# A change to a kernel

A Trainium2 kernel in Tile for eight cores. Each change is traced through the code before it is run; then its result is given, and at the end why.

## The inputs

From the reference program:

~~~python
kernel_name = 'mk_xattn_ffn_d1_seqx_r4_a1f975'
~~~

The reference program's inputs, by name, type and shape, before any split over the cores:

~~~text
x: bfloat16 [4, 512, 512]
ctx_1024: bfloat16 [4, 512, 256]
L0_xattn_Wq: bfloat16 [512, 512]
L0_xattn_bq: bfloat16 [512]
L0_xattn_Wk: bfloat16 [256, 512]
L0_xattn_bk: bfloat16 [512]
L0_xattn_Wv: bfloat16 [256, 512]
L0_xattn_bv: bfloat16 [512]
L0_xattn_Wkv_dca: bfloat16 [256, 1024]
L0_xattn_bkv_dca: bfloat16 [1024]
L0_xattn_qn_w: bfloat16 [32]
L0_xattn_qn_b: bfloat16 [32]
L0_xattn_kn_w: bfloat16 [32]
L0_xattn_kn_b: bfloat16 [32]
L0_xattn_kn_dca_w: bfloat16 [32]
L0_xattn_kn_dca_b: bfloat16 [32]
L0_xattn_Wo: bfloat16 [512, 512]
L0_xattn_bo: bfloat16 [512]
L0_ffn_gate_w: bfloat16 [64, 512]
L0_ffn_w_gate: bfloat16 [64, 352, 512]
L0_ffn_w_up: bfloat16 [64, 352, 512]
L0_ffn_w_down: bfloat16 [64, 512, 352]
L0_ffn_sh_gate: bfloat16 [704, 512]
L0_ffn_sh_up: bfloat16 [704, 512]
L0_ffn_sh_down: bfloat16 [512, 704]
~~~

## The kernel

This version passes the check below. Parts that the changes do not touch are left out, as marked.

~~~python
from contextlib import ExitStack
import concourse.bass as bass
from concourse import mybir
from concourse.masks import make_identity
BF = mybir.dt.bfloat16
F32 = mybir.dt.float32
I32 = mybir.dt.int32
ALU = mybir.AluOpType
ACTF = mybir.ActivationFunctionType
AX = mybir.AxisListType
RG = [list(range(8))]
CORES = ("core_a", "core_b", "hbm")
D, H, HD, NK, NDCA = 512, 16, 32, 496, 16
NE, F, CAP, FS = 8, 352, 384, 704
NT = 16
FT = [(0, 128), (128, 128), (256, 96)]
ST = [(i * 128, min(128, FS - i * 128)) for i in range(6)]
DUMMY = 2048
def input_shard_spec():
    return {
        "x": (("core_a", "core_b"), "hbm", None),
        "ctx_1024": (("core_a", "core_b"), None, None),
        "L0_ffn_w_gate": (CORES, None, None),
        "L0_ffn_w_up": (CORES, None, None),
        "L0_ffn_w_down": (CORES, None, None),
    }
def kernel(tc, ins, outs):
    nc = tc.nc
    out = outs[0]
    V, S, G, PE = nc.vector, nc.scalar, nc.gpsimd, nc.tensor
    A = {k.replace("L0_xattn_", "").replace("L0_ffn_", ""): v for k, v in ins.items()}
    ydram = nc.dram_tensor("ydram", [2048 + CAP, D], BF, kind="Internal")
    xall = nc.dram_tensor("xall", [2048, D], BF, kind="Internal")
    with ExitStack() as es:
        cst = es.enter_context(tc.sbuf_pool(name="cst", bufs=1))
        wts = es.enter_context(tc.sbuf_pool(name="wts", bufs=1))
        ptr = es.enter_context(tc.psum_pool(name="ptr", bufs=2))
        S.preload_act_table_set("natural_log_exp_and_others")
        pid = V.partition_id()
        p1 = es.enter_context(ExitStack())
        stg = p1.enter_context(tc.sbuf_pool(name="stg", bufs=4))
        at = p1.enter_context(tc.sbuf_pool(name="at", bufs=1))
        tmp = p1.enter_context(tc.sbuf_pool(name="tmp", bufs=2))
        pb = p1.enter_context(tc.psum_pool(name="pb", bufs=2))
        cb = at.tile([128, 4, 256], BF, name="cb")
        nc.sync.dma_start(out=cb[:], in_=A["ctx_1024"][0, :, :].rearrange("(a p) d -> p a d", p=128))
        xb = at.tile([128, 2, D], BF, name="xb")
        nc.sync.dma_start(out=xb[:], in_=A["x"][0, :, :].rearrange("(a p) d -> p a d", p=128))
        wkv = at.tile([128, 2, 2, D], BF, name="wkv")
        nc.scalar.dma_start(out=wkv[:, :, 0, :], in_=A["Wk"][:, :].rearrange("(a p) d -> p a d", p=128))
        nc.scalar.dma_start(out=wkv[:, :, 1, :], in_=A["Wv"][:, :].rearrange("(a p) d -> p a d", p=128))
        wq = at.tile([128, 4, D], BF, name="wq")
        nc.sync.dma_start(out=wq[:], in_=A["Wq"][:, :].rearrange("(a p) d -> p a d", p=128))
        aff0 = at.tile([6, 32], BF, name="aff0")
        for i, nm in enumerate(("qn_w", "qn_b", "kn_w", "kn_b", "kn_dca_w", "kn_dca_b")):
            nc.scalar.dma_start(out=aff0[i:i + 1, :], in_=A[nm][:].unsqueeze(0))
        wdc = at.tile([128, 2, 1024], BF, name="wdc")
        nc.scalar.dma_start(out=wdc[:], in_=A["Wkv_dca"][:, :].rearrange("(a p) d -> p a d", p=128))
        ident = cst.tile([128, 128], BF, name="ident")
        make_identity(nc, ident[:])
        brow = at.tile([1, 3072], BF, name="brow")
        for nm, o, n in (("bk", 512, 512), ("bv", 1024, 512), ("bq", 0, 512), ("bkv_dca", 1536, 1024), ("bo", 2560, 512)):
            nc.gpsimd.dma_start(out=brow[:, o:o + n], in_=A[nm][:].unsqueeze(0))
        ones = cst.tile([128, 128], BF, name="ones")
        V.memset(ones[:], 1.0)
        onesr = at.tile([1, 512], BF, name="onesr")
        V.memset(onesr[:], 1.0)
        epsc = cst.tile([128, 2], F32, name="epsc")
        V.memset(epsc[:, 0:1], 1e-5)
        V.memset(epsc[:, 1:2], 1e-6)
        hmn = at.tile([128, 128], BF, name="hmn")
        V.memset(hmn[:], 0.0)
        for r in range(4):
            V.memset(hmn[32 * r:32 * r + 32, 32 * r:32 * r + 32], 1.0 / HD)
        selj = cst.tile([16, 8, 16], BF, name="selj")
        G.memset(selj[:], 1.0)
        G.affine_select(out=selj[:], in_=selj[:], compare_op=ALU.is_equal, fill=0.0, base=0, pattern=[[0, 8], [1, 16]], channel_multiplier=-1)
        bmask = cst.tile([128, 8, 32], BF, name="bmask")
        G.memset(bmask[:], 1.0)
        G.affine_select(out=bmask[:], in_=bmask[:], compare_op=ALU.is_ge, fill=0.0, base=0, pattern=[[-16, 8], [0, 32]], channel_multiplier=1)
        G.affine_select(out=bmask[:], in_=bmask[:], compare_op=ALU.is_ge, fill=0.0, base=15, pattern=[[16, 8], [0, 32]], channel_multiplier=-1)
        dve_only = [False]
        def evac(o, i, k):
            if dve_only[0] or k % 3 < 2:
                V.tensor_copy(o, i)
            else:
                S.copy(o, i)
        cnt = [0]
        def next_evac(o, i):
            evac(o, i, cnt[0])
            cnt[0] += 1
        wgT = wts.tile([128, 4, NE * F], BF, name="wgT")
        wuT = wts.tile([128, 4, NE * F], BF, name="wuT")
        wdT = wts.tile([128, NE, 3, D], BF, name="wdT")
        shT = wts.tile([128, 2, 4, FS], BF, name="shT")
        sdT = wts.tile([128, 6, D], BF, name="sdT")
        def weight_units():
            for i, nm in enumerate(("sh_gate", "sh_up")):
                t = stg.tile([128, 6, D], BF, name="sg")
                nc.sync.dma_start(out=t[:, 0:5, :], in_=A[nm][0:640, :].rearrange("(a p) d -> p a d", p=128))
                nc.sync.dma_start(out=t[:64, 5, :], in_=A[nm][640:704, :])
                for f2 in range(3):
                    n = 256 if f2 < 2 else 192
                    ps = ptr.tile([128, 4, 256], BF, name="tr")
# ... lines 105 to 111 left out
            t = stg.tile([128, 4, FS], BF, name="sg")
            nc.sync.dma_start(out=t[:], in_=A["sh_down"][:, :].rearrange("(a p) f -> p a f", p=128))
            for f2 in range(3):
                ps = ptr.tile([128, 2, 512], BF, name="tr")
# ... lines 116 to 127 left out
            for c in range(4):
                t0, t1 = (0, 6, 12, 18, 22)[c], (0, 6, 12, 18, 22)[c + 1]
                for nm, dst in (("w_gate", wgT), ("w_up", wuT)):
                    t = stg.tile([128, 6, D], BF, name="sg")
                    src = A[nm][:, :, :].flatten_outer_dims()
                    nc.sync.dma_start(out=t[:, 0:t1 - t0, :], in_=src[t0 * 128:t1 * 128, :].rearrange("(a p) d -> p a d", p=128))
                    for tp in range(t0, t1, 2):
                        ps = ptr.tile([128, 4, 256], BF, name="tr")
# ... lines 136 to 140 left out
                t = stg.tile([128, 2, 4, F], BF, name="sg")
                src = A["w_down"][:, :, :].flatten_outer_dims()
                nc.sync.dma_start(out=t[:].rearrange("p e a f -> p (e a) f"), in_=src[c * 1024:(c + 1) * 1024, :].rearrange("(a p) f -> p a f", p=128))
                for e2 in range(2):
                    e = c * 2 + e2
                    ps = ptr.tile([128, 2, 512], BF, name="tr")
# ... lines 147 to 151 left out
                ps = ptr.tile([128, 2, 512], BF, name="tr")
# ... lines 153 to 157 left out
        units = weight_units()
        def pump(n=1):
            for _ in range(n):
                if next(units, "end") == "end":
                    return
        def row_norm(dst, src, eps, f32dst=None):
            st = tmp.tile([128, 2, 6], F32, name="st")
            mv = tmp.tile([128, 2, 2], F32, name="mv")
            for a in range(2):
                V.bn_stats(st[:, a, :], src[:, a, :])
                V.bn_aggr(mv[:, a, :], st[:, a, :])
            rs = tmp.tile([128, 2], F32, name="rs")
            ve = tmp.tile([128, 2], F32, name="ve")
            S.activation(ve[:], mv[:, :, 1], ACTF.Ln, bias=epsc[:, 0:1])
            S.activation(rs[:], ve[:], ACTF.Exp, scale=-0.5)
            for a in range(2):
                V.tensor_scalar(dst[:, a, :], src[:, a, :], mv[:, a, 0:1], rs[:, a:a + 1], ALU.subtract, ALU.mult)
        def transpose_rows(dst, src, k0=0):
            ps = ptr.tile([128, 4, 256], BF, name="tr")
            for a in range(2):
                for k in range(4):
                    PE.transpose(ps[:, k, a * 128:(a + 1) * 128], src[:, a, k * 128:(k + 1) * 128], ident[:])
            evac(dst[:], ps[:], k0)
        def centre(dst, src, groups, eng):
            sm = tmp.tile([src.shape[0], groups], F32, name="csm")
            mn = tmp.tile([src.shape[0], groups], F32, name="cmn")
            V.reduce_sum(sm[:], src, AX.X)
            V.tensor_scalar_mul(mn[:], sm[:], 1.0 / HD)
            m = mn[:]
            if len(src.shape) == 4:
                m = m.rearrange("p (a h) -> p a h", a=src.shape[1]).unsqueeze(3)
            else:
                m = m.unsqueeze(2)
            eng.tensor_tensor(dst, src, m.to_broadcast(list(src.shape)), ALU.subtract)
        cT = at.tile([128, 2, 512], BF, name="cT")
        psc = ptr.tile([128, 2, 512], BF, name="tr")
        for a in range(4):
            for k in range(2):
                PE.transpose(psc[:, k, a * 128:(a + 1) * 128], cb[:, a, k * 128:(k + 1) * 128], ident[:])
        V.tensor_copy(cT[:], psc[:])
        wkv5 = wkv[:].rearrange("p a f (h t d) -> p a (f h) t d", t=2, d=HD)
        wk3 = wkv[:].rearrange("p a f (h t d) -> p (a f h) t d", t=2, d=HD)[:, :, 0, :]
        wkc = at.tile([128, 2, H, HD], BF, name="wkc")
        centre(wkc[:].rearrange("p a h d -> p (a h) d"), wk3, 32, V)
        bkv5 = brow[:, 512:1536].rearrange("o (h t d) -> o h t d", t=2, d=HD)
        bkc = at.tile([1, H, HD], BF, name="bkc")
        centre(bkc[:], bkv5[:, :, 0, :], 16, V)
        xa = at.tile([128, 2, D], BF, name="xa")
        row_norm(xa, xb, 1e-5)
        xaT = at.tile([128, 4, 256], BF, name="xaT")
        transpose_rows(xaT, xa)
        wqc = wq
        centre(wqc[:].rearrange("p a (h d) -> p (a h) d", d=HD), wq[:].rearrange("p a (h d) -> p (a h) d", d=HD), 64, G)
        bqc = brow[:, 0:512].rearrange("o (h d) -> o h d", d=HD)
        centre(bqc, bqc, 16, V)
        aff4 = at.tile([6, 4, 32], BF, name="aff4")
        V.tensor_copy(aff4[:], aff0[:].unsqueeze(1).to_broadcast([6, 4, 32]))
        psa = ptr.tile([128, 6], BF, name="tr")
        PE.transpose(psa[:], aff4[:].rearrange("p a b -> p (a b)"), ident[:6, :6])
        aff = at.tile([128, 6], F32, name="aff")
        V.tensor_copy(aff[:], psa[:])
        sc = float(HD) ** -0.5
        V.tensor_scalar_mul(aff[:, 0:2], aff[:, 0:2], sc)
        vsb = at.tile([128, 4, H, HD + 1], BF, name="vsb")
        G.memset(vsb[:, :, :, HD:HD + 1], 1.0)
        kT = at.tile([128, 4, 512], BF, name="kT")
        G.memset(kT[:, :, NK:512], 0.0)
        qT = at.tile([128, 4, 256], BF, name="qT")
        def head_norm(dst, ps, pv, n, ac):
            sq = tmp.tile([128, 512], BF, name="hsq")
            S.square(sq[:, :n], ps)
            PE.matmul(pv, hmn[:], sq[:, :n], start=True, stop=True)
            rs = tmp.tile([128, 512], F32, name="hrs")
            S.activation(rs[:, :n], pv, ACTF.Ln, bias=epsc[:, 1:2])
            S.activation(rs[:, :n], rs[:, :n], ACTF.Exp, scale=-0.5)
            kn = tmp.tile([128, 512], BF, name="hkn")
            V.scalar_tensor_tensor(kn[:, :n], ps, aff[:, ac:ac + 1], rs[:, :n], ALU.mult, ALU.mult)
            return kn
        for b in range(4):
            ps = pb.tile([128, 2, 512], F32, name="big")
            for k in range(2):
                PE.matmul(ps[:, 0, :], wkc[:, k, 4 * b:4 * b + 4, :], cT[:, k, :], start=(k == 0), stop=False)
            PE.matmul(ps[:, 0, :], bkc[:, 4 * b:4 * b + 4, :], onesr[:], start=False, stop=True)
            kn = head_norm(None, ps[:, 0, :], ps[:, 1, :], 512, 2)
            V.tensor_scalar(kT[:, b, 0:NK], kn[:, 0:NK], aff[:, 3:4], None, ALU.add)
            pump(1)
        for b2 in range(2):
            ps = pb.tile([128, 2, 512], F32, name="big")
            for j in range(2):
                b = b2 * 2 + j
                o = ps[:, 0, j * 256:(j + 1) * 256]
                for k in range(4):
                    PE.matmul(o, wqc[:, k, b * 128:(b + 1) * 128], xaT[:, k, :], start=(k == 0), stop=False)
                PE.matmul(o, bqc[:, 4 * b:4 * b + 4, :], onesr[:, :256], start=False, stop=True)
            qn = head_norm(None, ps[:, 0, :], ps[:, 1, :], 512, 0)
            V.tensor_scalar(qT[:, 2 * b2:2 * b2 + 2, :], qn[:].rearrange("p (b t) -> p b t", b=2), aff[:, 1:2], None, ALU.add)
            pump(1)
        for kt in range(4):
            np_ = 128 if kt < 3 else NK - 384
            ps = pb.tile([128, 512], F32, name="sm")
            for k in range(2):
                PE.matmul(ps[:np_, :], cT[:, k, kt * 128:kt * 128 + np_], wkv5[:, k, :, 1, :], start=(k == 0), stop=False)
            PE.matmul(ps[:np_, :], ones[0:1, :np_], bkv5[:, :, 1, :], start=False, stop=True)
            S.copy(vsb[:np_, kt, :, 0:HD], ps[:np_, :].rearrange("p (h d) -> p h d", d=HD))
            pump(1)
        sqk = at.tile([128, 4, 512], BF, name="sqk")
        sqq = at.tile([128, 4, 256], BF, name="sqq")
        G.tensor_tensor(sqk[:], kT[:], kT[:], ALU.mult)
        G.tensor_tensor(sqq[:], qT[:], qT[:], ALU.mult)
        pn = pb.tile([128, 96], F32, name="sm")
        hs4 = hmn[:].rearrange("p (r d) -> p r d", d=HD)[:, :, 0]
        for b in range(4):
            for a in range(2):
                PE.matmul(pn[:, (a * 4 + b) * 4:(a * 4 + b) * 4 + 4], sqq[:, b, a * 128:(a + 1) * 128], hs4, start=True, stop=True)
            for kt in range(4):
                PE.matmul(pn[:, 32 + (kt * 4 + b) * 4:36 + (kt * 4 + b) * 4], sqk[:, b, kt * 128:(kt + 1) * 128], hs4, start=True, stop=True)
        mx = tmp.tile([128, 2], BF, name="mx")
        V.reduce_max(mx[:, 0:1], pn[:, 0:32], AX.X)
        V.reduce_max(mx[:, 1:2], pn[:, 32:96], AX.X)
        pmx = ptr.tile([1, 2, 128], BF, name="tr")
        for i in range(2):
            PE.transpose(pmx[:, i, :], mx[:, i:i + 1], ident[:])
        m2 = tmp.tile([1, 2], F32, name="m2")
        V.reduce_max(m2[:], pmx[:], AX.X)
        flag = at.tile([1, 1], I32, name="flag")
        V.tensor_scalar(flag[:], m2[:, 0:1], m2[:, 1:2], 70.0 * 70.0 / 1024.0, ALU.mult, ALU.is_gt)
        wdk = wdc[:, :, 0:512].rearrange("p a (h d) -> p a h d", d=HD)
        centre(wdk, wdk, 32, G)
        wdcc = wdc
        bdc = brow[:, 1536:2048].rearrange("o (h d) -> o h d", d=HD)
        centre(bdc, bdc, 16, V)
        psd = pb.tile([128, 2, 512], F32, name="big")
        for b in range(4):
            for k in range(2):
                PE.matmul(psd[:, 0, b * 16:(b + 1) * 16], wdcc[:, k, b * 128:(b + 1) * 128], cT[:, k, NK:512], start=(k == 0), stop=False)
            PE.matmul(psd[:, 0, b * 16:(b + 1) * 16], bdc[:, 4 * b:4 * b + 4, :], onesr[:, :16], start=False, stop=True)
        kdn = head_norm(None, psd[:, 0, :64], psd[:, 1, :64], 64, 4)
        bdk = at.tile([128, 4, 4, 16], BF, name="bdk")
        G.memset(bdk[:], 0.0)
        for r in range(4):
            V.tensor_scalar(bdk[32 * r:32 * r + 32, :, r, :], kdn[32 * r:32 * r + 32, :64].rearrange("p (b j) -> p b j", j=16), aff[32 * r:32 * r + 32, 5:6], None, ALU.add)
        psv0 = pb.tile([16, 512], F32, name="sm")
        for k in range(2):
            PE.matmul(psv0[:], cT[:, k, NK:512], wdc[:, k, 512:1024], start=(k == 0), stop=False)
        PE.matmul(psv0[:], ones[0:1, :16], brow[:, 2048:2560], start=False, stop=True)
        vd = at.tile([16, 512], BF, name="vd")
        S.copy(vd[:], psv0[:])
        bdv = at.tile([128, 2, 8, HD], BF, name="bdv")
        psv = pb.tile([128, 2, 256], F32, name="sm")
        for hf in range(2):
            PE.matmul(psv[:, hf, :], selj[:].rearrange("j h k -> j (h k)"), vd[:, hf * 256:(hf + 1) * 256], start=True, stop=True)
        for hf in range(2):
            V.tensor_tensor(bdv[:, hf, :, :], psv[:, hf, :].rearrange("p (h d) -> p h d", d=HD), bmask[:], ALU.mult)
        pss = pb.tile([128, 2, 256], F32, name="sm")
        for a in range(2):
            for b in range(4):
                PE.matmul(pss[:, a, b * 64:(b + 1) * 64], qT[:, b, a * 128:(a + 1) * 128], bdk[:, b, :, :], start=True, stop=True)
        sd3 = pss[:].rearrange("p a (h j) -> p (a h) j", j=16)
        md = tmp.tile([128, 32], F32, name="md")
        V.reduce_max(md[:], sd3, AX.X)
        sd = tmp.tile([128, 32, 16], F32, name="hrs")
        V.tensor_tensor(sd[:], sd3, md[:].unsqueeze(2).to_broadcast([128, 32, 16]), ALU.subtract)
        ed = tmp.tile([128, 32, 16], F32, name="hrs")
        S.activation(ed[:], sd[:], ACTF.Exp)
        zd = tmp.tile([128, 32], F32, name="zd")
        V.reduce_sum(zd[:], ed[:], AX.X)
        rd = tmp.tile([128, 32], F32, name="rd")
        V.reciprocal(rd[:], zd[:])
        pd = tmp.tile([128, 32, 16], BF, name="hkn")
        V.tensor_tensor(pd[:], ed[:], rd[:].unsqueeze(2).to_broadcast([128, 32, 16]), ALU.mult)
        pst = ptr.tile([128, 4, 128], BF, name="tr")
        pdT = at.tile([128, 4, 128], BF, name="pdT")
        for g in range(4):
            PE.transpose(pst[:, g, :], pd[:, g * 8:(g + 1) * 8, :], ident[:])
        V.tensor_copy(pdT[:], pst[:])
        cxd = at.tile([128, 2, 512], F32, name="cxd")
        psx = pb.tile([128, 2, 512], F32, name="big")
        for a in range(2):
            for hf in range(2):
                PE.matmul(psx[:, a, hf * 256:(hf + 1) * 256], pdT[:, a * 2 + hf, :], bdv[:, hf, :, :], start=True, stop=True)
        S.copy(cxd[:], psx[:])
        utri = cst.tile([128, 128], BF, name="utri")
        G.memset(utri[:], 1.0)
        G.affine_select(out=utri[:], in_=utri[:], compare_op=ALU.is_gt, fill=0.0, base=0, pattern=[[1, 128]], channel_multiplier=-1)
        iot = cst.tile([128, 128], BF, name="iot")
        G.iota(iot[:], pattern=[[1, 128]], base=0, channel_multiplier=0, allow_small_or_imprecise_dtypes=True)
        pcol = cst.tile([128, 1], F32, name="pcol")
        G.iota(pcol[:], pattern=[[0, 1]], base=0, channel_multiplier=1, allow_small_or_imprecise_dtypes=True)
        tcon = cst.tile([128, NT, NE, 3], BF, name="tcon")
        G.iota(tcon[:].rearrange("p t e j -> p t (e j)"), pattern=[[1, NT], [0, NE * 3]], base=1, channel_multiplier=0, allow_small_or_imprecise_dtypes=True)
        dumo = cst.tile([128, 3], F32, name="dumo")
        G.iota(dumo[:], pattern=[[128, 3]], base=DUMMY + 128, channel_multiplier=1, allow_small_or_imprecise_dtypes=True)
        zero = cst.tile([128, 1, D], BF, name="zero")
        G.memset(zero[:], 0.0)
        wo = at.tile([128, 4, D], BF, name="wo")
        nc.sync.dma_start(out=wo[:], in_=A["Wo"][:, :].rearrange("(a p) d -> p a d", p=128))
        gw = at.tile([64, D], BF, name="gw")
        nc.sync.dma_start(out=gw[:], in_=A["gate_w"][:, :])
        ctx = at.tile([128, 2, D], BF, name="wkc")
        dve_only[0] = True
        def pv_head(po, ptl, h):
            for a in range(2):
                for kt in range(4):
                    np_ = 128 if kt < 3 else NK - 384
                    PE.matmul(po[a][:, h % 8, :], ptl[:np_, kt, a * 128:(a + 1) * 128], vsb[:np_, kt, h, :], start=(kt == 0), stop=(kt == 3))
        def finish(po, hh):
            for a in range(2):
                rz = tmp.tile([128, 8], F32, name="rz")
                V.reciprocal(rz[:], po[a][:, :, HD])
                cm = tmp.tile([128, 8, HD], F32, name="cm")
                V.tensor_tensor(cm[:], po[a][:, :, 0:HD], rz[:].unsqueeze(2).to_broadcast([128, 8, HD]), ALU.mult)
                V.tensor_tensor(ctx[:, a, hh * 256:(hh + 1) * 256], cm[:].rearrange("p h d -> p (h d)"), cxd[:, a, hh * 256:(hh + 1) * 256], ALU.add)
        prev = None
        po = None
        for h in range(H):
            ps = pb.tile([128, 4, 256], F32, name="big")
            r = 32 * (h % 4)
            for kt in range(4):
                PE.matmul(ps[:, kt, :], kT[r:r + 32, h // 4, kt * 128:(kt + 1) * 128], qT[r:r + 32, h // 4, :], start=True, stop=True)
            ptl = tmp.tile([128, 4, 256], BF, name="ptl")
            S.activation(ptl[:], ps[:], ACTF.Exp)
            pump(1 + h % 2)
            if prev is not None:
                if prev[1] % 8 == 0:
                    po = [pb.tile([128, 8, HD + 1], F32, name="sm") for _ in range(2)]
# ... lines 383 to 386 left out
        pv_head(po, *prev)
        finish(po, 1)
        dve_only[0] = False
        unsafe = nc.values_load(flag[0:1, 0:1], min_val=0, max_val=1)
        with tc.If(unsafe != 0):
            sel = at.tile([128, 4, 128], BF, name="sel")
            nm = at.tile([128, 2, H], F32, name="nm")
            for a in range(2):
                for hp in range(8):
                    ps = pb.tile([128, 2, 512], F32, name="big")
                    for i in range(2):
                        h = hp * 2 + i
                        r = 32 * (h % 4)
                        PE.matmul(ps[:, i, 0:NK], qT[r:r + 32, h // 4, a * 128:(a + 1) * 128], kT[r:r + 32, h // 4, 0:NK], start=True, stop=True)
                    V.tensor_reduce(nm[:, a, hp * 2:hp * 2 + 2], ps[:, :, 0:NK], AX.X, ALU.max, negate=True)
            nmb = at.tile([128, 2, 4, 32], BF, name="nmb")
            G.memset(nmb[:, :, :, H:32], 0.0)
            for a in range(2):
                V.tensor_copy(nmb[:, a, :, 0:H], nm[:, a, :].unsqueeze(1).to_broadcast([128, 4, H]))
            pst = ptr.tile([128, 256], BF, name="tr")
            for a in range(2):
                PE.transpose(pst[:, a * 128:(a + 1) * 128], nmb[:, a, :, :], ident[:])
            nmT = at.tile([128, 256], BF, name="nmT")
            V.tensor_copy(nmT[:], pst[:])
            for h in range(H):
                if h % 8 == 0:
                    po = [pb.tile([128, 8, HD + 1], F32, name="sm") for _ in range(2)]
                r = 32 * (h % 4)
                if h % 4 == 0:
                    for r2 in range(4):
                        V.tensor_copy(sel[32 * r2:32 * r2 + 32, r2, :], ident[32 * r2:32 * r2 + 32, 32 * r2 + h + r2:32 * r2 + h + r2 + 1].to_broadcast([32, 128]))
                ps = pb.tile([128, 4, 256], F32, name="big")
                for kt in range(4):
                    PE.matmul(ps[:, kt, :], kT[r:r + 32, h // 4, kt * 128:(kt + 1) * 128], qT[r:r + 32, h // 4, :], start=True, stop=False)
                    PE.matmul(ps[:, kt, :], sel[r:r + 32, h % 4, :], nmT[r:r + 32, :], start=False, stop=True)
                ptl = tmp.tile([128, 4, 256], BF, name="ptl")
                S.activation(ptl[:], ps[:], ACTF.Exp)
                pv_head(po, ptl, h)
                if h % 8 == 7:
                    finish(po, h // 8)
        cxT = at.tile([128, 4, 256], BF, name="xaT")
        transpose_rows(cxT, ctx)
        x1 = wts.tile([128, 2, D], F32, name="x1")
        for a in range(2):
            ps = pb.tile([128, 512], F32, name="sm")
            for k in range(4):
                PE.matmul(ps[:], cxT[:, k, a * 128:(a + 1) * 128], wo[:, k, :], start=(k == 0), stop=False)
            PE.matmul(ps[:], ones[0:1, :], brow[:, 2560:3072], start=False, stop=True)
            V.tensor_tensor(x1[:, a, :], ps[:], xb[:, a, :], ALU.add)
        xn = at.tile([128, 2, D], F32, name="wdc")
        row_norm(xn, x1, 1e-5)
        xh = wts.tile([128, 2, D], BF, name="xh")
        V.tensor_copy(xh[:], xn[:])
        xl = at.tile([128, 2, D], BF, name="cb")
        V.tensor_tensor(xl[:], xn[:], xh[:], ALU.subtract)
        xhT = wts.tile([128, 4, 256], BF, name="xhT")
        transpose_rows(xhT, xh)
        xlT = at.tile([128, 4, 256], BF, name="xa")
        transpose_rows(xlT, xl, 3)
        gT = at.tile([128, 4, 64], BF, name="gT")
        pst = ptr.tile([128, 4, 64], BF, name="tr")
        for k in range(4):
            PE.transpose(pst[:, k, :], gw[:, k * 128:(k + 1) * 128], ident[:64, :64])
        V.tensor_copy(gT[:], pst[:])
        w2 = wts.tile([128, 2, 64], BF, name="w2")
        for a in range(2):
            ps = pb.tile([128, 64], F32, name="sm")
# ... lines 454 to 456 left out
            lg = tmp.tile([128, 64], F32, name="lg")
            V.tensor_copy(lg[:], ps[:])
            m8 = tmp.tile([128, 8], F32, name="m8")
            V.max(m8[:], lg[:])
            nmx = tmp.tile([128, 1], F32, name="nmx")
            V.tensor_scalar_mul(nmx[:], m8[:, 0:1], -1.0)
            e = tmp.tile([128, 64], F32, name="e")
            zz = tmp.tile([128, 1], F32, name="zz")
            S.activation(e[:], lg[:], ACTF.Exp, bias=nmx[:], accum_out=zz[:])
            V.tensor_scalar_max(e[:], e[:], 1e-30)
            em = tmp.tile([128, 64], F32, name="em")
            s6 = tmp.tile([128, 1], F32, name="s6")
            V.scalar_tensor_tensor(em[:], lg[:], m8[:, 5:6], e[:], ALU.is_ge, ALU.mult, accum_out=s6[:])
            dn = tmp.tile([128, 1], F32, name="dn")
            V.scalar_tensor_tensor(dn[:], zz[:], 1e-20, s6[:], ALU.mult, ALU.add)
            rn = tmp.tile([128, 1], F32, name="rn")
            V.reciprocal(rn[:], dn[:])
            V.tensor_scalar_mul(w2[:, a, :], em[:], rn[:])
        wall = wts.tile([128, 8, 2, 64], BF, name="wall")
# ... lines 476 to 490 left out
        wc = ls.tile([128, NT, NE], BF, name="wc")
        V.tensor_copy(wc[:], wall[:].rearrange("p r a f -> p (r a) f")[:, :, bass.ds(pid * 8, 8)])
        mk = ls.tile([128, NT, NE], BF, name="mk")
        V.tensor_scalar(mk[:], wc[:], 0.0, None, ALU.is_gt)
        pp = pf.tile([128, NT, NE], F32, name="o")
# ... lines 496 to 499 left out
        pos = ls.tile([128, NT, NE], F32, name="pos")
        V.tensor_copy(pos[:], pp[:])
        vm = ls.tile([128, NT, NE], BF, name="vm")
        V.scalar_tensor_tensor(vm[:], pos[:], float(CAP), mk[:], ALU.is_lt, ALU.mult)
        j1 = ls.tile([128, NT, NE], F32, name="j1")
        V.tensor_scalar(j1[:], pos[:], 128.0, None, ALU.is_ge)
        jf = ls.tile([128, NT, NE], F32, name="jf")
        V.scalar_tensor_tensor(jf[:], pos[:], 256.0, j1[:], ALU.is_ge, ALU.add)
        pm = ls.tile([128, NT, NE], F32, name="pm")
        V.scalar_tensor_tensor(pm[:], jf[:], -128.0, pos[:], ALU.mult, ALU.add)
        V.scalar_tensor_tensor(pm[:], pm[:], 1.0, vm[:], ALU.add, ALU.mult)
        pmd = ls.tile([128, NT, NE, 2], BF, name="pmd")
        V.tensor_scalar(pmd[:], pm[:].unsqueeze(3).to_broadcast([128, NT, NE, 2]), 1.0, None, ALU.subtract)
        R = ls.tile([128, NT, NE, 3, 3], BF, name="R")
        bj = ls.tile([128, NT, NE, 3], BF, name="bj")
# ... lines 515 to 519 left out
        base = ls.tile([128, 2, D], F32, name="base")
        hs = ls.tile([128, 6, 256], BF, name="hs")
        for f in range(6):
            f0, fn = ST[f]
            pg = pf.tile([128, CAP], F32, name="g")
            pu = pf.tile([128, CAP], F32, name="u")
# ... lines 526 to 529 left out
            sg = lt.tile([128, CAP], BF, name="sgl")
            S.activation(sg[:fn, :256], pg[:fn, :256], ACTF.Silu)
            V.tensor_tensor(hs[:fn, f, :], pu[:fn, :256], sg[:fn, :256], ALU.mult)
        for a in range(2):
            po_ = pf.tile([128, 512], F32, name="o")
# ... lines 535 to 539 left out
        def make_list(e):
            oh = lt.tile([128, NT, 64, 2], BF, name="oh")
            V.tensor_tensor(oh[:], iot[:].rearrange("p (s b) -> p s b", b=2).unsqueeze(1).to_broadcast([128, NT, 64, 2]),
                            pmd[:, :, e, :].unsqueeze(2).to_broadcast([128, NT, 64, 2]), ALU.is_equal)
            pl = pf.tile([128, 9], F32, name="o")
            for t in range(NT):
                PE.matmul(pl[:], oh[:, t, :, :], R[:, t, e, :, :], start=(t == 0), stop=(t == NT - 1))
            L = ls.tile([128, 3, 3], F32, name=f"L{e}")
            V.tensor_copy(L[:].rearrange("p a b -> p (a b)"), pl[:])
            idf = lt.tile([128, 3], F32, name="idf")
            V.scalar_tensor_tensor(idf[:], L[:, 1, :], 128.0, L[:, 0, :], ALU.mult, ALU.add)
            gi = lt.tile([128, 3], I32, name="gi")
            V.tensor_scalar(gi[:], idf[:], 128.0, 0.0, ALU.subtract, ALU.max)
            emp = lt.tile([128, 3], F32, name="emp")
            V.scalar_tensor_tensor(emp[:], L[:, 1, :], 0.0, dumo[:], ALU.is_equal, ALU.mult)
            si = ls.tile([128, 3], I32, name=f"si{e}")
            V.scalar_tensor_tensor(si[:], idf[:], -128.0, emp[:], ALU.add, ALU.add)
            xg = lg_.tile([128, 3, D], BF, name="xg")
# ... lines 558 to 561 left out
        def make_xT(e):
            L, si, xg = lst[e]
            xgT = lt.tile([128, 4, CAP], BF, name="xgT")
            ps = ptr.tile([128, 4, 256], BF, name="tr")
# ... lines 566 to 569 left out
            ps = ptr.tile([128, 4, 128], BF, name="tr")
# ... lines 571 to 574 left out
        def gate_up(e):
            xgT = xts[e]
            hT = lt.tile([128, 3, CAP], BF, name="hT")
            for m, (f0, fn) in enumerate(FT):
                pg = pf.tile([128, CAP], F32, name="g")
                pu = pf.tile([128, CAP], F32, name="u")
# ... lines 581 to 585 left out
                sg = lt.tile([128, CAP], BF, name="sgl")
# ... lines 587 to 589 left out
        def down(e, hT):
            L, si, xg = lst[e]
            eo = lt.tile([128, 3, D], BF, name="eo")
            grp = f"sc{e}"
            for j in range(3):
                po_ = pf.tile([128, 512], F32, name="o")
                for m, (f0, fn) in enumerate(FT):
                    PE.matmul(po_[:], hT[:fn, m, j * 128:(j + 1) * 128], wdT[:fn, e, m, :], start=(m == 0), stop=(m == 2))
                S.activation(eo[:, j, :], po_[:], ACTF.Copy, scale=L[:, 2, j:j + 1])
                i = G.indirect_dma_start(out=ydram[:], out_offset=bass.IndirectOffsetOnAxis(ap=si[:, j:j + 1], axis=0), in_=eo[:, j, :], in_offset=None, compute_op=ALU.add)
                tc.declare_no_dep(i.ins, group=grp, reason="rows of one expert are distinct") if j else None
                tc.add_to_no_dep_group(grp, i.ins)
# ... lines 602 to 615 left out
        y8 = ls.tile([128, 8, 2, D], BF, name="y8")
# ... lines 617 to 620 left out
        fin = ls.tile([128, 2, D], BF, name="fin")
        for a in range(2):
            po_ = pf.tile([128, 512], F32, name="o")
# ... lines 624 to 626 left out
        fall = ls.tile([128, 8, 2, D], BF, name="fall")
# ... lines 628 to 633 left out
~~~

## The check

Each version is built for the chip and then run in the instruction-level simulator with its race detector on. The run must end, and the outputs must be finite and agree with the reference within bounds. A version can fail by a data race, a semaphore race, a deadlock, NaN or inf, wrong values, a read of memory that it has not written, or a refusal by the build. The simulator fills memory that was never written with NaN and refuses most reads of bytes that still belong to an earlier tile. Tile gives a tile its slot at its first write; tiles of one tag take their slots in the order in which the code first writes them, while other ready work may be reordered; a deadlock over slots is found when the kernel is built.

## Change 1, to the kernel above

~~~diff
--- before.py
+++ after.py
@@ -42,25 +42,29 @@
         at = p1.enter_context(tc.sbuf_pool(name="at", bufs=1))
         tmp = p1.enter_context(tc.sbuf_pool(name="tmp", bufs=2))
         pb = p1.enter_context(tc.psum_pool(name="pb", bufs=2))
+        brow = at.tile([1, 3072], BF, name="brow")
+        def load_bias(eng, nm, o, n):
+            eng.dma_start(out=brow[:, o:o + n], in_=A[nm][:].unsqueeze(0))
         cb = at.tile([128, 4, 256], BF, name="cb")
+        load_bias(nc.sync, "bk", 512, 512)
+        load_bias(nc.sync, "bv", 1024, 512)
         nc.sync.dma_start(out=cb[:], in_=A["ctx_1024"][0, :, :].rearrange("(a p) d -> p a d", p=128))
         xb = at.tile([128, 2, D], BF, name="xb")
         nc.sync.dma_start(out=xb[:], in_=A["x"][0, :, :].rearrange("(a p) d -> p a d", p=128))
         wkv = at.tile([128, 2, 2, D], BF, name="wkv")
         nc.scalar.dma_start(out=wkv[:, :, 0, :], in_=A["Wk"][:, :].rearrange("(a p) d -> p a d", p=128))
         nc.scalar.dma_start(out=wkv[:, :, 1, :], in_=A["Wv"][:, :].rearrange("(a p) d -> p a d", p=128))
+        load_bias(nc.scalar, "bq", 0, 512)
         wq = at.tile([128, 4, D], BF, name="wq")
         nc.sync.dma_start(out=wq[:], in_=A["Wq"][:, :].rearrange("(a p) d -> p a d", p=128))
         aff0 = at.tile([6, 32], BF, name="aff0")
         for i, nm in enumerate(("qn_w", "qn_b", "kn_w", "kn_b", "kn_dca_w", "kn_dca_b")):
             nc.scalar.dma_start(out=aff0[i:i + 1, :], in_=A[nm][:].unsqueeze(0))
+        load_bias(nc.scalar, "bkv_dca", 1536, 1024)
         wdc = at.tile([128, 2, 1024], BF, name="wdc")
         nc.scalar.dma_start(out=wdc[:], in_=A["Wkv_dca"][:, :].rearrange("(a p) d -> p a d", p=128))
         ident = cst.tile([128, 128], BF, name="ident")
         make_identity(nc, ident[:])
-        brow = at.tile([1, 3072], BF, name="brow")
-        for nm, o, n in (("bk", 512, 512), ("bv", 1024, 512), ("bq", 0, 512), ("bkv_dca", 1536, 1024), ("bo", 2560, 512)):
-            nc.gpsimd.dma_start(out=brow[:, o:o + n], in_=A[nm][:].unsqueeze(0))
         ones = cst.tile([128, 128], BF, name="ones")
         V.memset(ones[:], 1.0)
         onesr = at.tile([1, 512], BF, name="onesr")
@@ -222,7 +226,8 @@
         G.memset(vsb[:, :, :, HD:HD + 1], 1.0)
         kT = at.tile([128, 4, 512], BF, name="kT")
         G.memset(kT[:, :, NK:512], 0.0)
-        qT = at.tile([128, 4, 256], BF, name="qT")
+        qm = at.tile([128, 4, 4, 256], BF, name="qm")
+        G.memset(qm[:], 0.0)
         def head_norm(dst, ps, pv, n, ac):
             sq = tmp.tile([128, 512], BF, name="hsq")
             S.square(sq[:, :n], ps)
@@ -250,7 +255,9 @@
                     PE.matmul(o, wqc[:, k, b * 128:(b + 1) * 128], xaT[:, k, :], start=(k == 0), stop=False)
                 PE.matmul(o, bqc[:, 4 * b:4 * b + 4, :], onesr[:, :256], start=False, stop=True)
             qn = head_norm(None, ps[:, 0, :], ps[:, 1, :], 512, 0)
-            V.tensor_scalar(qT[:, 2 * b2:2 * b2 + 2, :], qn[:].rearrange("p (b t) -> p b t", b=2), aff[:, 1:2], None, ALU.add)
+            for r in range(4):
+                rr = slice(32 * r, 32 * r + 32)
+                V.tensor_scalar(qm[rr, 2 * b2:2 * b2 + 2, r, :], qn[rr, :].rearrange("p (b t) -> p b t", b=2), aff[rr, 1:2], None, ALU.add)
             pump(1)
         for kt in range(4):
             np_ = 128 if kt < 3 else NK - 384
@@ -260,82 +267,105 @@
             PE.matmul(ps[:np_, :], ones[0:1, :np_], bkv5[:, :, 1, :], start=False, stop=True)
             S.copy(vsb[:np_, kt, :, 0:HD], ps[:np_, :].rearrange("p (h d) -> p h d", d=HD))
             pump(1)
-        sqk = at.tile([128, 4, 512], BF, name="sqk")
-        sqq = at.tile([128, 4, 256], BF, name="sqq")
-        G.tensor_tensor(sqk[:], kT[:], kT[:], ALU.mult)
-        G.tensor_tensor(sqq[:], qT[:], qT[:], ALU.mult)
-        pn = pb.tile([128, 96], F32, name="sm")
-        hs4 = hmn[:].rearrange("p (r d) -> p r d", d=HD)[:, :, 0]
-        for b in range(4):
-            for a in range(2):
-                PE.matmul(pn[:, (a * 4 + b) * 4:(a * 4 + b) * 4 + 4], sqq[:, b, a * 128:(a + 1) * 128], hs4, start=True, stop=True)
-            for kt in range(4):
-                PE.matmul(pn[:, 32 + (kt * 4 + b) * 4:36 + (kt * 4 + b) * 4], sqk[:, b, kt * 128:(kt + 1) * 128], hs4, start=True, stop=True)
-        mx = tmp.tile([128, 2], BF, name="mx")
-        V.reduce_max(mx[:, 0:1], pn[:, 0:32], AX.X)
-        V.reduce_max(mx[:, 1:2], pn[:, 32:96], AX.X)
-        pmx = ptr.tile([1, 2, 128], BF, name="tr")
-        for i in range(2):
-            PE.transpose(pmx[:, i, :], mx[:, i:i + 1], ident[:])
-        m2 = tmp.tile([1, 2], F32, name="m2")
-        V.reduce_max(m2[:], pmx[:], AX.X)
         flag = at.tile([1, 1], I32, name="flag")
-        V.tensor_scalar(flag[:], m2[:, 0:1], m2[:, 1:2], 70.0 * 70.0 / 1024.0, ALU.mult, ALU.is_gt)
-        wdk = wdc[:, :, 0:512].rearrange("p a (h d) -> p a h d", d=HD)
-        centre(wdk, wdk, 32, G)
-        wdcc = wdc
-        bdc = brow[:, 1536:2048].rearrange("o (h d) -> o h d", d=HD)
-        centre(bdc, bdc, 16, V)
-        psd = pb.tile([128, 2, 512], F32, name="big")
-        for b in range(4):
+        cxd = at.tile([128, 2, 512], F32, name="cxd")
+        def side_work():
+            sqk = at.tile([128, 4, 512], BF, name="wq")
+            sqq = at.tile([128, 4, 256], BF, name="cb")
+            G.tensor_tensor(sqk[:], kT[:], kT[:], ALU.mult)
+            for r in range(4):
+                rr = slice(32 * r, 32 * r + 32)
+                G.tensor_tensor(sqq[rr], qm[rr, :, r, :], qm[rr, :, r, :], ALU.mult)
+            yield
+            pn = pb.tile([128, 96], F32, name="sm")
+            hs4 = hmn[:].rearrange("p (r d) -> p r d", d=HD)[:, :, 0]
+            for b in range(4):
+                for a in range(2):
+                    PE.matmul(pn[:, (a * 4 + b) * 4:(a * 4 + b) * 4 + 4], sqq[:, b, a * 128:(a + 1) * 128], hs4, start=True, stop=True)
+                for kt in range(4):
+                    PE.matmul(pn[:, 32 + (kt * 4 + b) * 4:36 + (kt * 4 + b) * 4], sqk[:, b, kt * 128:(kt + 1) * 128], hs4, start=True, stop=True)
+            yield
+            mx = tmp.tile([128, 2], BF, name="mx")
+            V.reduce_max(mx[:, 0:1], pn[:, 0:32], AX.X)
+            V.reduce_max(mx[:, 1:2], pn[:, 32:96], AX.X)
+            yield
+            pmx = ptr.tile([1, 2, 128], BF, name="tr")
+            for i in range(2):
+                PE.transpose(pmx[:, i, :], mx[:, i:i + 1], ident[:])
+            yield
+            m2 = tmp.tile([1, 2], F32, name="m2")
+            V.reduce_max(m2[:], pmx[:], AX.X)
+            V.tensor_scalar(flag[:], m2[:, 0:1], m2[:, 1:2], 70.0 * 70.0 / 1024.0, ALU.mult, ALU.is_gt)
+            wdk = wdc[:, :, 0:512].rearrange("p a (h d) -> p a h d", d=HD)
+            centre(wdk, wdk, 32, G)
+            wdcc = wdc
+            bdc = brow[:, 1536:2048].rearrange("o (h d) -> o h d", d=HD)
+            centre(bdc, bdc, 16, V)
+            yield
+            psd = pb.tile([128, 2, 512], F32, name="big")
+            for b in range(4):
+                for k in range(2):
+                    PE.matmul(psd[:, 0, b * 16:(b + 1) * 16], wdcc[:, k, b * 128:(b + 1) * 128], cT[:, k, NK:512], start=(k == 0), stop=False)
+                PE.matmul(psd[:, 0, b * 16:(b + 1) * 16], bdc[:, 4 * b:4 * b + 4, :], onesr[:, :16], start=False, stop=True)
+            psv0 = pb.tile([16, 512], F32, name="sm")
             for k in range(2):
-                PE.matmul(psd[:, 0, b * 16:(b + 1) * 16], wdcc[:, k, b * 128:(b + 1) * 128], cT[:, k, NK:512], start=(k == 0), stop=False)
-            PE.matmul(psd[:, 0, b * 16:(b + 1) * 16], bdc[:, 4 * b:4 * b + 4, :], onesr[:, :16], start=False, stop=True)
-        kdn = head_norm(None, psd[:, 0, :64], psd[:, 1, :64], 64, 4)
-        bdk = at.tile([128, 4, 4, 16], BF, name="bdk")
-        G.memset(bdk[:], 0.0)
-        for r in range(4):
-            V.tensor_scalar(bdk[32 * r:32 * r + 32, :, r, :], kdn[32 * r:32 * r + 32, :64].rearrange("p (b j) -> p b j", j=16), aff[32 * r:32 * r + 32, 5:6], None, ALU.add)
-        psv0 = pb.tile([16, 512], F32, name="sm")
-        for k in range(2):
-            PE.matmul(psv0[:], cT[:, k, NK:512], wdc[:, k, 512:1024], start=(k == 0), stop=False)
-        PE.matmul(psv0[:], ones[0:1, :16], brow[:, 2048:2560], start=False, stop=True)
-        vd = at.tile([16, 512], BF, name="vd")
-        S.copy(vd[:], psv0[:])
-        bdv = at.tile([128, 2, 8, HD], BF, name="bdv")
-        psv = pb.tile([128, 2, 256], F32, name="sm")
-        for hf in range(2):
-            PE.matmul(psv[:, hf, :], selj[:].rearrange("j h k -> j (h k)"), vd[:, hf * 256:(hf + 1) * 256], start=True, stop=True)
-        for hf in range(2):
-            V.tensor_tensor(bdv[:, hf, :, :], psv[:, hf, :].rearrange("p (h d) -> p h d", d=HD), bmask[:], ALU.mult)
-        pss = pb.tile([128, 2, 256], F32, name="sm")
-        for a in range(2):
-            for b in range(4):
-                PE.matmul(pss[:, a, b * 64:(b + 1) * 64], qT[:, b, a * 128:(a + 1) * 128], bdk[:, b, :, :], start=True, stop=True)
-        sd3 = pss[:].rearrange("p a (h j) -> p (a h) j", j=16)
-        md = tmp.tile([128, 32], F32, name="md")
-        V.reduce_max(md[:], sd3, AX.X)
-        sd = tmp.tile([128, 32, 16], F32, name="hrs")
-        V.tensor_tensor(sd[:], sd3, md[:].unsqueeze(2).to_broadcast([128, 32, 16]), ALU.subtract)
-        ed = tmp.tile([128, 32, 16], F32, name="hrs")
-        S.activation(ed[:], sd[:], ACTF.Exp)
-        zd = tmp.tile([128, 32], F32, name="zd")
-        V.reduce_sum(zd[:], ed[:], AX.X)
-        rd = tmp.tile([128, 32], F32, name="rd")
-        V.reciprocal(rd[:], zd[:])
-        pd = tmp.tile([128, 32, 16], BF, name="hkn")
-        V.tensor_tensor(pd[:], ed[:], rd[:].unsqueeze(2).to_broadcast([128, 32, 16]), ALU.mult)
-        pst = ptr.tile([128, 4, 128], BF, name="tr")
-        pdT = at.tile([128, 4, 128], BF, name="pdT")
-        for g in range(4):
-            PE.transpose(pst[:, g, :], pd[:, g * 8:(g + 1) * 8, :], ident[:])
-        V.tensor_copy(pdT[:], pst[:])
-        cxd = at.tile([128, 2, 512], F32, name="cxd")
-        psx = pb.tile([128, 2, 512], F32, name="big")
-        for a in range(2):
+                PE.matmul(psv0[:], cT[:, k, NK:512], wdc[:, k, 512:1024], start=(k == 0), stop=False)
+            PE.matmul(psv0[:], ones[0:1, :16], brow[:, 2048:2560], start=False, stop=True)
+            vd = at.tile([16, 512], BF, name="vd")
+            V.tensor_copy(vd[:], psv0[:])
+            sqd = tmp.tile([128, 64], BF, name="sqd")
+            S.square(sqd[:], psd[:, 0, :64])
+            yield
+            PE.matmul(psd[:, 1, :64], hmn[:], sqd[:], start=True, stop=True)
+            rsd = tmp.tile([128, 64], F32, name="rsd")
+            S.activation(rsd[:], psd[:, 1, :64], ACTF.Ln, bias=epsc[:, 1:2])
+            S.activation(rsd[:], rsd[:], ACTF.Exp, scale=-0.5)
+            kdn = tmp.tile([128, 64], BF, name="kdn")
+            V.scalar_tensor_tensor(kdn[:], psd[:, 0, :64], aff[:, 4:5], rsd[:], ALU.mult, ALU.mult)
+            bdk = at.tile([128, 4, 4, 16], BF, name="bdk")
+            G.memset(bdk[:], 0.0)
+            for r in range(4):
+                V.tensor_scalar(bdk[32 * r:32 * r + 32, :, r, :], kdn[32 * r:32 * r + 32, :64].rearrange("p (b j) -> p b j", j=16), aff[32 * r:32 * r + 32, 5:6], None, ALU.add)
+            bdv = at.tile([128, 2, 8, HD], BF, name="bdv")
+            psv = pb.tile([128, 2, 256], F32, name="sm")
             for hf in range(2):
-                PE.matmul(psx[:, a, hf * 256:(hf + 1) * 256], pdT[:, a * 2 + hf, :], bdv[:, hf, :, :], start=True, stop=True)
-        S.copy(cxd[:], psx[:])
+                PE.matmul(psv[:, hf, :], selj[:].rearrange("j h k -> j (h k)"), vd[:, hf * 256:(hf + 1) * 256], start=True, stop=True)
+            for hf in range(2):
+                V.tensor_tensor(bdv[:, hf, :, :], psv[:, hf, :].rearrange("p (h d) -> p h d", d=HD), bmask[:], ALU.mult)
+            yield
+            pss = pb.tile([128, 2, 256], F32, name="sm")
+            for a in range(2):
+                for b in range(4):
+                    for r in range(4):
+                        PE.matmul(pss[:, a, b * 64 + r * 16:b * 64 + (r + 1) * 16], qm[:, b, r, a * 128:(a + 1) * 128], bdk[:, b, r, :], start=True, stop=True)
+            sd3 = pss[:].rearrange("p a (h j) -> p (a h) j", j=16)
+            yield
+            md = tmp.tile([128, 32], F32, name="md")
+            V.reduce_max(md[:], sd3, AX.X)
+            sd = tmp.tile([128, 32, 16], F32, name="hrs")
+            V.tensor_tensor(sd[:], sd3, md[:].unsqueeze(2).to_broadcast([128, 32, 16]), ALU.subtract)
+            ed = tmp.tile([128, 32, 16], F32, name="hrs")
+            S.activation(ed[:], sd[:], ACTF.Exp)
+            zd = tmp.tile([128, 32], F32, name="zd")
+            V.reduce_sum(zd[:], ed[:], AX.X)
+            rd = tmp.tile([128, 32], F32, name="rd")
+            V.reciprocal(rd[:], zd[:])
+            pd = tmp.tile([128, 32, 16], BF, name="hkn")
+            V.tensor_tensor(pd[:], ed[:], rd[:].unsqueeze(2).to_broadcast([128, 32, 16]), ALU.mult)
+            yield
+            pst = ptr.tile([128, 4, 128], BF, name="tr")
+            pdT = at.tile([128, 4, 128], BF, name="pdT")
+            for g in range(4):
+                PE.transpose(pst[:, g, :], pd[:, g * 8:(g + 1) * 8, :], ident[:])
+            V.tensor_copy(pdT[:], pst[:])
+            yield
+            psx = pb.tile([128, 2, 512], F32, name="big")
+            for a in range(2):
+                for hf in range(2):
+                    PE.matmul(psx[:, a, hf * 256:(hf + 1) * 256], pdT[:, a * 2 + hf, :], bdv[:, hf, :, :], start=True, stop=True)
+            V.tensor_copy(cxd[:], psx[:])
+            yield
+        side = side_work()
         utri = cst.tile([128, 128], BF, name="utri")
         G.memset(utri[:], 1.0)
         G.affine_select(out=utri[:], in_=utri[:], compare_op=ALU.is_gt, fill=0.0, base=0, pattern=[[1, 128]], channel_multiplier=-1)
@@ -351,6 +381,7 @@
         G.memset(zero[:], 0.0)
         wo = at.tile([128, 4, D], BF, name="wo")
         nc.sync.dma_start(out=wo[:], in_=A["Wo"][:, :].rearrange("(a p) d -> p a d", p=128))
+        load_bias(nc.sync, "bo", 2560, 512)
         gw = at.tile([64, D], BF, name="gw")
         nc.sync.dma_start(out=gw[:], in_=A["gate_w"][:, :])
         ctx = at.tile([128, 2, D], BF, name="wkc")
@@ -371,11 +402,11 @@
         po = None
         for h in range(H):
             ps = pb.tile([128, 4, 256], F32, name="big")
-            r = 32 * (h % 4)
             for kt in range(4):
-                PE.matmul(ps[:, kt, :], kT[r:r + 32, h // 4, kt * 128:(kt + 1) * 128], qT[r:r + 32, h // 4, :], start=True, stop=True)
+                PE.matmul(ps[:, kt, :], kT[:, h // 4, kt * 128:(kt + 1) * 128], qm[:, h // 4, h % 4, :], start=True, stop=True)
             ptl = tmp.tile([128, 4, 256], BF, name="ptl")
             S.activation(ptl[:], ps[:], ACTF.Exp)
+            next(side, None)
             pump(1 + h % 2)
             if prev is not None:
                 if prev[1] % 8 == 0:
@@ -384,41 +415,35 @@
                 if prev[1] % 8 == 7:
                     finish(po, prev[1] // 8)
             prev = (ptl, h)
+        for _ in side:
+            pass
         pv_head(po, *prev)
         finish(po, 1)
         dve_only[0] = False
         unsafe = nc.values_load(flag[0:1, 0:1], min_val=0, max_val=1)
         with tc.If(unsafe != 0):
-            sel = at.tile([128, 4, 128], BF, name="sel")
-            nm = at.tile([128, 2, H], F32, name="nm")
+            nm = at.tile([128, 2, H], BF, name="nm")
             for a in range(2):
                 for hp in range(8):
                     ps = pb.tile([128, 2, 512], F32, name="big")
                     for i in range(2):
                         h = hp * 2 + i
-                        r = 32 * (h % 4)
-                        PE.matmul(ps[:, i, 0:NK], qT[r:r + 32, h // 4, a * 128:(a + 1) * 128], kT[r:r + 32, h // 4, 0:NK], start=True, stop=True)
+                        PE.matmul(ps[:, i, 0:NK], qm[:, h // 4, h % 4, a * 128:(a + 1) * 128], kT[:, h // 4, 0:NK], start=True, stop=True)
                     V.tensor_reduce(nm[:, a, hp * 2:hp * 2 + 2], ps[:, :, 0:NK], AX.X, ALU.max, negate=True)
-            nmb = at.tile([128, 2, 4, 32], BF, name="nmb")
-            G.memset(nmb[:, :, :, H:32], 0.0)
-            for a in range(2):
-                V.tensor_copy(nmb[:, a, :, 0:H], nm[:, a, :].unsqueeze(1).to_broadcast([128, 4, H]))
-            pst = ptr.tile([128, 256], BF, name="tr")
-            for a in range(2):
-                PE.transpose(pst[:, a * 128:(a + 1) * 128], nmb[:, a, :, :], ident[:])
-            nmT = at.tile([128, 256], BF, name="nmT")
+            pst = ptr.tile([16, 256], BF, name="tr")
+            for a in range(2):
+                PE.transpose(pst[:, a * 128:(a + 1) * 128], nm[:, a, :], ident[:])
+            nmT = at.tile([16, 256], BF, name="nmT")
             V.tensor_copy(nmT[:], pst[:])
+            sel = at.tile([16, 16, 128], BF, name="xa")
+            V.tensor_copy(sel[:], ident[0:16, 0:16].unsqueeze(2).to_broadcast([16, 16, 128]))
             for h in range(H):
                 if h % 8 == 0:
                     po = [pb.tile([128, 8, HD + 1], F32, name="sm") for _ in range(2)]
-                r = 32 * (h % 4)
-                if h % 4 == 0:
-                    for r2 in range(4):
-                        V.tensor_copy(sel[32 * r2:32 * r2 + 32, r2, :], ident[32 * r2:32 * r2 + 32, 32 * r2 + h + r2:32 * r2 + h + r2 + 1].to_broadcast([32, 128]))
                 ps = pb.tile([128, 4, 256], F32, name="big")
                 for kt in range(4):
-                    PE.matmul(ps[:, kt, :], kT[r:r + 32, h // 4, kt * 128:(kt + 1) * 128], qT[r:r + 32, h // 4, :], start=True, stop=False)
-                    PE.matmul(ps[:, kt, :], sel[r:r + 32, h % 4, :], nmT[r:r + 32, :], start=False, stop=True)
+                    PE.matmul(ps[:, kt, :], kT[:, h // 4, kt * 128:(kt + 1) * 128], qm[:, h // 4, h % 4, :], start=True, stop=False)
+                    PE.matmul(ps[:, kt, :], sel[:, h, :], nmT[:], start=False, stop=True)
                 ptl = tmp.tile([128, 4, 256], BF, name="ptl")
                 S.activation(ptl[:], ps[:], ACTF.Exp)
                 pv_head(po, ptl, h)
~~~

### Trace

1. The hunks in diff order.
 - Bias loads: `brow` is created earlier. `load_bias` moves bk and bv to sync, and bq and bkv_dca to scalar; bo goes to sync next to `wo`.
 - `qT` [128,4,256] becomes `qm` [128,4,4,256], zeroed by GpSimd, with four quadrant writes per `b2`.
 - The straight-line flag and dca block becomes the generator `side_work`. `sqk` takes tag "wq" and `sqq` tag "cb". `flag` and `cxd` are created outside it. PSUM tags are "sm", "big" and "tr".
 - The head loop uses full 128-row operands and calls `next(side, None)` once per head. `for _ in side` drains the rest after the loop.
 - The `If` block: `nm` is BF, `nmT` has 16 rows, and `sel` takes tag "xa".

2. Biases. Does any read precede its load? `bkc` reads columns 512:1536, loaded from bk and bv at the top. `bqc` reads 0:512, and `bdc` and the value bias read 1536:2560; both loads are written earlier. bo fills 2560:3072 before its only read, the `x1` matmul. The five ranges tile 0:3072, so each reader has its writer, and Tile derives the waits.

3. `qm`. `G.memset(qm[:], 0.0)` precedes `V.tensor_scalar(qm[rr, 2 * b2:2 * b2 + 2, r, :], ...)`. For r=0 rows 0:32 are written, for r=3 rows 96:128; input, scalar and output all start in quadrant r. For head h, the score contracts 128 rows of `kT[:, h // 4, ...]` against `qm[:, h // 4, h % 4, :]`, whose rows outside quadrant h%4 are zero. `kT` is complete: 0:496 by V and 496:512 by memset. So the product equals the old 32-row one. The pss columns `b * 64 + r * 16` likewise match the old (b, r, j) layout.

4. Space. `qm` is 4*4*256*2 = 8192 bytes against 2048, so +6144. Dropping the separate `sqk` (4096) and `sqq` (2048) tags returns 6144. `sel` is 16*128*2 = 4096 in tag "xa", which was 2048, but the old `sel` (1024) and the old `nmb` tag (512) go. Growth is small. PSUM: "tr" 2 banks, "big" 2 x 2 banks, "sm" 2 banks, total 8 as before.

5. Reused SBUF tags. `wq` is last read by the q projection matmuls, before `side` starts; `sqk` then fits its 4096 bytes. `cb` is last read by the `psc` transposes, and `xl` takes that tag after `sqq`. `xa` was last read by `transpose_rows(xaT, xa)`; `sel` then `xlT` follow. Each old tile has its last read ahead of the successor's first write.

6. The generator run by hand. Segments end at each `yield`, and head h runs segment h:
 - h=0: `sqk`, `sqq`.
 - h=1: `pn`.
 - h=2: `mx`.
 - h=3: `pmx`.
 - h=4: `m2`, `flag`, the centring.
 - h=5: `psd`, `psv0`, `vd`, `sqd`.
 - h=6: `kdn`, `bdk`, `psv`, `bdv`.
 - h=7: `pss`.
 - h=8: softmax up to `pd`.
 - h=9: `pst`, `pdT`.
 - h=10: `psx` and `V.tensor_copy(cxd[:], psx[:])`.
 From h=11 the call only resumes to the end or returns None. The drain finds nothing left.

7. Who reads `cxd`, and when? `finish` has `V.tensor_tensor(ctx[...], cm[...], cxd[:, a, hh * 256:(hh + 1) * 256], ALU.add)`. The loop calls it under `if prev[1] % 8 == 7`. At h=8, `prev[1]` is 7, so `finish(po, 0)` is emitted there, with `cxd[:, 0, 0:256]` and `cxd[:, 1, 0:256]` as inputs. By then nine segments, 0 to 8, have been emitted. The only write of `cxd` is in segment 10, two heads later. In the old code `S.copy(cxd[:], psx[:])` stood before the loop. Some of lines 383 to 386 are left out, but the diff shows no added advance of `side` there.

8. What does the missing write mean? Dependencies follow the order in which instructions are traced, so the reads at h=8 have no producer, and the later copy becomes a write-after-read behind them. Nothing can move the copy ahead of `finish(po, 0)`. Both column halves 0:256 that this call uses are unwritten on every schedule. `finish(po, 1)` after the loop is fine. The first call reads bytes of a tile that has had no write and therefore no slot.

9. "sm" slots, two of them. At h=1 `pn` takes one; `po[0]` takes the other, and `po[1]` gets `pn`'s after the two `reduce_max` of h=2. Does that cycle? Those reductions depend only on `pn`, so it resolves. At h=5 `psv0` needs an "sm" slot, but both belong to `po` until `finish(po, 0)` at h=8. The chain from `psv0` through `psv`, `pss`, `pd` and `psx` ends in `cxd`. If `finish` had waited for `cxd`, this would be a closed circle: `psv0` waits for `po`, `po` for `finish`, `finish` for `cxd`, `cxd` for `psv0`. As traced, `finish` carries no dependency on the later copy, so that circle is missing its edge. The PV matmuls of heads 4 to 7 can be scheduled past the waiting `psv0`. What remains is that a read of a slotless `cxd` could itself be seen by the builder as a tile that never becomes ready.

10. "big" slots. At h=5 the score tile is followed by `psd`; `psd` is released by `kdn` in segment 6, after the h=6 score tile, which can take the slot freed by the h=5 Exp. `psd` needs only `sqd` and `hmn` to finish, so no wait comes back to it.

11. The `If` block. `nm` [128,16] transposes to [16,128], twice into `pst` [16,256]. `sel[:, h, :]` is row h of the identity spread over 128 columns, so the matmul adds `nm` of head h to every key. BF storage of a max rounds as the former copy to BF `nmb` did. `flag` is written at h=4, before `values_load`.

12. Weighing. The unwritten read of `cxd` at h=8 is certain from the printed order and comes before any numerical question. The rival forms are a build-time deadlock over the slotless tile together with the "sm" pressure, and NaN reaching the output. The forecast is failure through a read of memory that was never written; deadlock is the next likeliest.

Verdict before the run: it reads memory that it has not written, or goes out of bounds (chance of passing: 3 in 100).

### Result

The version read memory that it had not written, or went out of bounds.

~~~text
concourse.bass_interp.WorkerFailure: Worker process crashed during simulation: 1 (exit code 1), 2 (exit code 1), 3 (exit code 1), 4 (exit code 1), 5 (exit code 1), 6 (exit code 1), 7 (exit code 1), 8 (exit code 1)
Worker 1 raised RuntimeError: Attempt to read data for sbuf tensor cxd_459 (id: 69) accessed memory that's uninitialized
(The other workers' errors are in this exception's `raised`, and on stderr.)
~~~

## Trying a fix

Steps 7 and 8 found the fault: `cxd_459` in the message is the `cxd` that `finish(po, 0)` reads unwritten. Eleven segments must precede it. Step 9's circle then becomes real, so here `psv0`, `psv` and `pss` leave tag "sm" for "big".

~~~diff
--- before.py
+++ after.py
@@ -308,5 +308,5 @@
                     PE.matmul(psd[:, 0, b * 16:(b + 1) * 16], wdcc[:, k, b * 128:(b + 1) * 128], cT[:, k, NK:512], start=(k == 0), stop=False)
                 PE.matmul(psd[:, 0, b * 16:(b + 1) * 16], bdc[:, 4 * b:4 * b + 4, :], onesr[:, :16], start=False, stop=True)
-            psv0 = pb.tile([16, 512], F32, name="sm")
+            psv0 = pb.tile([16, 512], F32, name="big")
             for k in range(2):
                 PE.matmul(psv0[:], cT[:, k, NK:512], wdc[:, k, 512:1024], start=(k == 0), stop=False)
@@ -328,5 +328,5 @@
                 V.tensor_scalar(bdk[32 * r:32 * r + 32, :, r, :], kdn[32 * r:32 * r + 32, :64].rearrange("p (b j) -> p b j", j=16), aff[32 * r:32 * r + 32, 5:6], None, ALU.add)
             bdv = at.tile([128, 2, 8, HD], BF, name="bdv")
-            psv = pb.tile([128, 2, 256], F32, name="sm")
+            psv = pb.tile([128, 2, 256], F32, name="big")
             for hf in range(2):
                 PE.matmul(psv[:, hf, :], selj[:].rearrange("j h k -> j (h k)"), vd[:, hf * 256:(hf + 1) * 256], start=True, stop=True)
@@ -334,5 +334,5 @@
                 V.tensor_tensor(bdv[:, hf, :, :], psv[:, hf, :].rearrange("p (h d) -> p h d", d=HD), bmask[:], ALU.mult)
             yield
-            pss = pb.tile([128, 2, 256], F32, name="sm")
+            pss = pb.tile([128, 2, 256], F32, name="big")
             for a in range(2):
                 for b in range(4):
@@ -407,5 +407,6 @@
             ptl = tmp.tile([128, 4, 256], BF, name="ptl")
             S.activation(ptl[:], ps[:], ACTF.Exp)
-            next(side, None)
+            for _ in range(2 if h >= 7 else 1):
+                next(side, None)
             pump(1 + h % 2)
             if prev is not None:
~~~

Heads 0 to 6 run seven segments and heads 7 and 8 two each, eleven in all, so `cxd` is written before `finish(po, 0)`. PSUM stays at 8 banks, since the three moved tiles fit a "big" slot. The risk is a slot wait among scores, `psd` and `psv0`; each release depends only on earlier work, so none should close. A second fault hidden by the crash, in values or the `If` arm, remains possible but less likely. Chance of passing: 85 in 100.

The patched version passed the check.

The run confirms that eleven segments by h=8 put the `cxd` copy before its first read; the patched version was not run on a chip. The patch cures the fault and keeps the interleaving, but three more side tiles now share "big" slots with the scores, beside `psd` and `psx`. The move off "sm" was not tested alone. `psd` is released by `kdn`, traced after the h=6 scores, but those scores can take the slot that the `vd` copy frees from `psv0`, so they need not wait for `kdn`. Adding `cxd` to `ctx` after the loop is another place to mend, with one more rounding while `ctx` is BF.

## Why change 1 failed

The rule comes from the code and the message together: a dependency follows the order in which instructions are traced, so a writer traced after its reader cannot supply it, and the simulator refuses the unwritten read. Before the change, `S.copy(cxd[:], psx[:])` stood in straight-line code ahead of the head loop, which protected both `finish` calls.

On a chip (not run) nothing would order the copy before the add either, so heads 0 to 7 would add stale bytes to `ctx`: real harm.

The trace in hindsight. The forecast was right. Steps 6 to 8 decided it and hold.

The result settles the doubt in steps 9 and 12: the build accepted the failing program, and the simulator stopped at the read, so neither a slot deadlock nor a refusal over `cxd` came first. The circle that step 9 describes was not tested: the patched version moves `psv0`, `psv` and `pss` to "big" in the same try that brings the copy forward. Only `pn` of the side work stays in "sm", and it is traced before `po` is. Step 7 rested partly on the left-out lines between the `po` allocation and `finish`, as it said; the message agrees with its reading.

To carry over. When straight-line work becomes a generator advanced once per loop trip, count the segments up to each result's write and compare with the trip at which the loop first reads that result.
